# A change to a kernel

A Trainium2 kernel in raw Bass. Each change is traced through the code before it is run; then its result is given, and at the end why.

## The inputs

The reference program's inputs, by name, type and shape:

~~~text
L0_attn_hidden_states: float32 [1, 1024, 256]
L0_attn_ln1_w: float32 [256]
L0_attn_W_in: float32 [256, 770]
L0_attn_conv_w: float32 [4, 512]
L0_attn_conv_b: float32 [512]
L0_attn_dt_bias: float32 [2]
L0_attn_A_log: float32 [2]
L0_attn_D: float32 [2]
L0_attn_norm_w: float32 [256]
L0_attn_W_out: float32 [256, 256]
L0_attn_ln2_w: float32 [256]
L0_attn_w1: float32 [256, 1024]
L0_attn_w3: float32 [256, 1024]
L0_attn_w2: float32 [1024, 256]
L0_ffn_factors: float32 [8, 256, 256]
L0_ffn_bias: float32 [256]
L1_attn_W_Q: float32 [32, 256, 64]
L1_attn_W_K: float32 [8, 256, 64]
L1_attn_W_V: float32 [8, 256, 64]
L1_attn_W_O: float32 [8, 64, 256]
L1_ffn_gate_w: float32 [8, 256]
L1_ffn_w1: float32 [8, 704, 256]
L1_ffn_w3: float32 [8, 704, 256]
L1_ffn_w2: float32 [8, 256, 704]
~~~

## The kernel

This version passes the check below. Parts that the changes do not touch are left out, as marked.

~~~python
from contextlib import ExitStack
import numpy as np
import concourse.bass as bass
from concourse import mybir
F32 = mybir.dt.float32
BF16 = mybir.dt.bfloat16
I32 = mybir.dt.int32
U32 = mybir.dt.uint32
ALU = mybir.AluOpType
ACT = mybir.ActivationFunctionType
AX_X = mybir.AxisListType.X
P = 128
T = 1024
TT = T // P
D = 256
KD = D // P
GT = 4
GROUPS = TT // GT
GW = GT * P
EPS = 1e-5
H_SSD = 2
N_IN = 770
CONV_BLOCKS = 4
TAPS = 4
FF = 1024
FB = FF // P
# ... lines 27 to 33 left out
I = 704
# ... lines 35 to 40 left out
C_LN1, C_NORM, C_LN2, C_CONVW, C_CONVB, C_DTB, C_ALOG, C_D = 0, 2, 4, 6, 22, 26, 28, 30
N_SMALL = 32
C_IDENT, C_LE, C_GT, C_LT, C_ONES, C_NEGS, C_NEGA, C_IOTA = 0, 128, 256, 384, 512, 640, 768, 896
N_CONST = C_IOTA + 24
def build(nc, x_in, small_in, const_in, w_in, w_out, f_w13, f_w2, factors, ffn_bias, wq, wk, wv, wo,
# ... lines 46 to 48 left out
    with ExitStack() as ctx:
        def sb(name, cols, dt=F32):
            return ctx.enter_context(nc.sbuf_tensor(name, [P, cols], dt))
        def sem(name):
            return ctx.enter_context(nc.semaphore(name))
# ... lines 54 to 64 left out
        win_sb = view(early, at, KD, N_IN); at += KD * N_IN
# ... lines 66 to 68 left out
        yg = view(early, at, KD, T); at += KD * T
        xpad = view(early, at, CONV_BLOCKS, T + TAPS - 1); ffn_a = [view(early, at, FB, GW)]
        at += CONV_BLOCKS * (T + TAPS - 1)
        cv = view(early, at, CONV_BLOCKS, T); ffn_a.append(view(early, at, FB, GW))
# ... lines 73 to 83 left out
        wout_sb = view(mid, at, KD, D); at += KD * D
        tok = view(mid, at, 2, 2 * P); at += 4 * P
        ddx = view(mid, at, 2, H_SSD * P); at += 4 * P
        ramp = view(mid, at, 2, H_SSD * P); at += 4 * P
        decays = view(mid, at, 2, 4 * P); at += 8 * P
        mt = view(mid, at, 2, H_SSD * P); at += 4 * P
        ce = view(mid, at, 2, H_SSD * P); at += 4 * P
# ... lines 91 to 98 left out
        xn_t = sb("xn", TT * D); xn = view(xn_t, 0, TT, D)
        hh_t = sb("hh", TT * D); hh = view(hh_t, 0, TT, D)
        hT_t = sb("hT", KD * T); hT = view(hT_t, 0, KD, T)
# ... lines 102 to 116 left out
        cst = sb("cst", N_CONST)
        ident, le_m, gt_m, lt_m, ones = (cst[:, c:c + P] for c in (C_IDENT, C_LE, C_GT, C_LT, C_ONES))
        iota = cst[:, C_IOTA:C_IOTA + 24]
        small = sb("small", N_SMALL)
        bias_sb = sb("bias_sb", D)
        gate_t = sb("gate_sb", KD * E); gate_sb = view(gate_t, 0, KD, E)
        ident_b = sb("ident_b", P, BF16)
        neg_s = sb("neg_s", H_SSD * P, BF16)
        neg_a = sb("neg_a", P, BF16)
        stats_t = sb("stats", TT * 6); stats = view(stats_t, 0, TT, 6)
        mv_t = sb("mv", TT * 2); mv = view(mv_t, 0, TT, 2)
        veps = sb("veps", TT); rstd = sb("rstd", TT)
        veps2 = sb("veps2", TT); rstd2 = sb("rstd2", TT)
        mhalf = sb("mhalf", TT)
        zero = sb("zero", D)
        dts_t = sb("dts", 10 * TT * H_SSD)
        dts = [view(dts_t, i * TT * H_SSD, TT, H_SSD) for i in range(10)]
# ... lines 134 to 143 left out
        top_i_t = sb("top_i", TT * 8, U32); top_i = view(top_i_t, 0, TT, 8)
        slot_i_t = sb("slot_i", TOP * TT, U32); slot_i = view(slot_i_t, 0, TOP, TT)
        ecmp = view(bias_sb, 0, 24, E)
        eid_f = sb("eid_f", 24)
# ... lines 148 to 153 stand in the diff
            "factors_loaded", "wq_loaded", "kv_loaded", "wo_loaded", "gate_loaded"))
        s_e13, s_e2 = sem("expert_w13_loaded"), sem("expert_w2_loaded")
        s_zeroed, s_zerodma = sem("zero_set"), sem("slots_cleared")
        s_cbf = sem("bf16_constants")
        s_pool0 = sem("pool_constants")
        s_var, s_rstd, s_hh, s_tr, s_hT = (sem(n) for n in (
            "variance", "rstd", "normalised", "transposed", "feature_major"))
        s_var2, s_rstd2 = sem("variance2"), sem("rstd2")
        s_proj, s_evac, s_conv, s_xbc = (sem(n) for n in ("in_proj", "in_evac", "conv_tap", "conv_silu"))
        s_dtp, s_dtv, s_dta = sem("dt_proj"), sem("dt_vector"), sem("dt_scalar")
        s_decp, s_dec, s_dd = sem("decay_sum"), sem("decay_exp"), sem("decay_dt")
        s_ramp, s_front_tr, s_front_seg, s_front_g = (sem(n) for n in (
            "ramp", "chunk_transposed", "segments", "bc_product"))
        s_tok, s_exp, s_mt, s_ce, s_ddx = (sem(n) for n in ("chunk_tokens", "decays", "mt", "ce", "ddx"))
        s_y, s_st, s_state, s_yg, s_sq, s_ss = (sem(n) for n in (
            "y_sum", "state_sum", "state", "y_gated", "y_squared", "square_sum"))
        s_yv, s_yr = sem("y_variance"), sem("y_rstd")
        s_wn = sem("wout_scaled")
        s_mo, s_r2 = sem("mixer_out"), sem("mixer_residual")
        s_xr = sem("x_plus_residual")
        s_gu, s_sg, s_fa, s_fo, s_x1 = (sem(n) for n in (
            "ffn_gate_up", "ffn_silu", "ffn_act", "ffn_out", "x1"))
        s_fsum, s_wqsum = sem("factors_summed"), sem("wq_summed")
        s_xb, s_mx, s_x2 = sem("x_plus_bias"), sem("mixing"), sem("x2")
        s_qkv, s_qa, s_qd = sem("qkv"), sem("qkv_scalar"), sem("qkv_vector")
        s_sc, s_max, s_pr, s_pt, s_pta, s_ptd, s_pv = (sem(n) for n in (
            "scores", "row_max", "probs", "probs_transposed", "pT_scalar", "pT_vector", "attended"))
        s_zn, s_zt, s_zT, s_ao, s_x3 = (sem(n) for n in (
            "z_normalised", "z_transposed", "zT", "attn_out", "x3"))
        s_lg, s_rv, s_ra, s_cnt = sem("logits"), sem("router_vector"), sem("router_scalar"), sem("counts")
        s_slots, s_scat = sem("slots"), sem("scattered")
        s_xs = [sem(f"slot_tile_loaded{b}") for b in range(2)]
        s_ext, s_exT, s_eg, s_eu, s_esg, s_ea = (sem(n) for n in (
            "slot_tile_transposed", "slot_tile_T", "expert_gate", "expert_up", "expert_silu", "expert_act"))
        s_eat, s_eaa, s_ead, s_ey, s_eyc = (sem(n) for n in (
            "act_transposed", "act_T_scalar", "act_T_vector", "expert_y", "expert_y_copied"))
        s_eys = [sem(f"expert_y_stored{b}") for b in range(2)]
        s_gath = sem("gathered")
        s_fin, s_out = sem("final"), sem("stored")
        s_dve, s_act, s_pool = sem("vector_chain"), sem("scalar_chain"), sem("pool_chain")
        def qkv_dst(q):
            g, j = divmod(q, 12)
            if j < 4:
                return qT[:, j, g * GW:(g + 1) * GW], float(DH) ** -0.5
            if j < 8:
                return kT[:, j - 4, g * GW:(g + 1) * GW], 1.0
# ... lines 200 to 214 stand in the diff
            sp.dma_start(wq_sb, wq).then_inc(s_wq, 16)
            sp.dma_start(fw13, f_w13).then_inc(s_ffnw, 16)
            sp.dma_start(fw2, f_w2.rearrange("(f p) n -> p f n", p=P)).then_inc(s_ffnw, 16)
            sp.dma_start(bias_sb[:, :], ffn_bias).then_inc(s_gate, 16)
            sp.dma_start(gate_sb, gate).then_inc(s_gate, 16)
            sp.wait_ge(s_zeroed, 1)
            for i in range(TILES_MAX):
                sp.dma_start(slots_in[i * P:(i + 1) * P, :], zero[:, :]).then_inc(s_zerodma, 16)
            sp.wait_ge(s_r2, TT)
            sp.dma_start(wk_sb, wk).then_inc(s_kv, 16)
            sp.dma_start(wv_sb, wv).then_inc(s_kv, 16)
            sp.wait_ge(s_x1, TT)
            sp.dma_start(wo_sb, wo.rearrange("(c p) n -> p c n", p=P)).then_inc(s_wo, 16)
            sp.wait_ge(s_qa, GROUPS * 6)
            sp.wait_ge(s_qd, GROUPS * 6)
            for e in range(E):
                sp.dma_start(ew1[:, e], m_w1[:, e]).then_inc(s_e13, 16)
                sp.dma_start(ew3[:, e], m_w3[:, e]).then_inc(s_e13, 16)
            sp.wait_ge(s_x3, TT)
            for e in range(E):
                sp.dma_start(ew2[:, e, 0:(IB - 1) * D], m_w2[:, e]).then_inc(s_e2, 16)
            sp.dma_start(mid[0:ILAST, :].rearrange("p (e r) -> p e r", e=E)[:, :, (IB - 1) * D:],
                         m_w2t).then_inc(s_e2, 16)
            def load_slots(i, b):
                sp.dma_start(xs[:, b], slots_in[bass.ts(i, P), :]).then_inc(s_xs[b], 16)
            sp.wait_ge(s_scat, TOP * TT * 16)
            for b in range(2):
                load_slots(b, b)
            with sp.Fori(0, LAST // 2 - 1) as j:
                for b in range(2):
                    sp.wait_ge(s_ext, 2 * j + b + 1)
                    load_slots(2 * j + b + 2, b)
            sp.wait_ge(s_ext, LAST - 1)
            load_slots(LAST, 0)
            for t in range(TT):
                sp.wait_ge(s_fin, t + 1)
                sp.dma_start(out[t * P:(t + 1) * P, :], x[:, t, :]).then_inc(s_out, 16)
            sp.wait_ge(s_out, TT * 16)
        @block.gpsimd
        def _(pool):
            n_pool = [0]
            def link(ins):
                n_pool[0] += 1
                ins.then_inc(s_pool, 1)
                pool.wait_ge(s_pool, n_pool[0])
            nc.gpsimd.memset(mhalf[:, :], -0.5).then_inc(s_pool0, 1)
# ... lines 261 to 277 stand in the diff
            nc.gpsimd.tensor_scalar(fac_sb[:, 0], fac_sb[:, 0], float(1.0 / np.sqrt(RANK)), None,
                                    ALU.mult).then_inc(s_fsum, 1)
            for c in range(TT):
                b = c % 2
                if c == 0:
# ... lines 283 to 292 stand in the diff
                if c >= 2:
# ... lines 294 to 328 stand in the diff
            for t in range(TT):
                for k in range(TOP):
                    nc.gpsimd.indirect_dma_start(
                        out=slots_in, out_offset=bass.IndirectOffsetOnAxis(ap=slot_i[:, k, t:t + 1], axis=0),
                        in_=hh[:, t, :], in_offset=None).then_inc(s_scat, 16)
# ... lines 334 to 336 left out
            for t in range(TT):
                for k, dst in enumerate((xn, hh)):
                    nc.gpsimd.indirect_dma_start(
                        out=dst[:, t, :], out_offset=None, in_=slots_out,
                        in_offset=bass.IndirectOffsetOnAxis(ap=slot_i[:, k, t:t + 1], axis=0)).then_inc(s_gath, 16)
        @block.scalar
        def _(act):
            n_act = [0]
            def link(ins):
# ... lines 346 to 367 stand in the diff
                    last = nc.scalar.activation(zs[:, fb, g * GW:(g + 1) * GW], bank, ACT.Silu)
                else:
                    c = fb - 2
                    nc.scalar.copy(xpad[:, c, TAPS - 1 + g * GW:TAPS - 1 + (g + 1) * GW], bank)
                    last = nc.scalar.activation(
                        cv[:, c, g * GW:(g + 1) * GW], bank, ACT.Identity,
# ... lines 374 to 389 stand in the diff
                act.wait_ge(s_yg, c + 1)
                if c >= 2:
                    act.wait_ge(s_ss, c - 1)
                nc.scalar.activation(sq[:, c % 2].rearrange("p (h l) -> p h l", h=H_SSD),
                                     yg[:, :, c * P:(c + 1) * P], ACT.Square).then_inc(s_sq, 1)
            for c in range(TT):
# ... lines 396 to 398 left out
                    act.wait_ge(s_st, c - 1)
                nc.scalar.copy(tok[:, b], ps[:, 0, 0:2 * P]).then_inc(s_tok, 1)
                act.wait_ge(s_front_seg, c + 1)
                nc.scalar.activation(decays[:, b], ps[:, 2, :], ACT.Exp).then_inc(s_exp, 1)
# ... lines 403 to 417 stand in the diff
            def attend(u):
                i, n = divmod(u, HEADS)
                w = (i + 1) * P
                act.wait_ge(s_max, u + 1)
# ... lines 422 to 426 left out
            def second_half(u):
                i, n = divmod(u, HEADS)
                if i >= 4:
# ... lines 430 to 432 left out
                    nc.scalar.copy(pT[:, u % 2, 512:(i + 1) * P], ps[:, 5, 0:(i - 3) * P]).then_inc(s_pta, 1)
            def z_feature_major(i):
                act.wait_ge(s_zt, i + 1)
                nc.scalar.copy(zT.rearrange("p a b -> p (a b)"), ps[:, 6 + i % 2, :]).then_inc(s_zT, 1)
            for u in range(TT * HEADS + 4):
                if u < TT * HEADS:
                    attend(u)
                if 2 <= u < TT * HEADS + 2:
# ... lines 441 to 447 stand in the diff
                act.wait_ge(s_eg, i + 1)
                act.wait_ge(s_ea, i)
                nc.scalar.activation(eg, ps[:, 0:2, 0:IH], ACT.Silu).then_inc(s_esg, 1)
            def expert_aT(i, b):
                act.wait_ge(s_eat, i + 1)
                nc.scalar.copy(eaT[:, b, 0:4, :].rearrange("p a b -> p (a b)"), ps[:, 4, :]).then_inc(s_eaa, 1)
            def expert_y(i, b, first=False):
# ... lines 455 to 457 left out
                nc.scalar.copy(ey[:, b], ps[:, 6, 0:D]).then_inc(s_eyc, 1)
# ... lines 459 to 474 left out
        def _(dve):
            n_dve = [0]
            def link(ins):
                n_dve[0] += 1
                ins.then_inc(s_dve, 1)
                dve.wait_ge(s_dve, n_dve[0])
            V = nc.vector
            def variances(ph, src, g):
                for t in range(g * GT, (g + 1) * GT):
                    if ph == PH_FFN:
                        dve.wait_ge(s_r2, t + 1)
                    elif ph == PH_FAC:
                        dve.wait_ge(s_x1, t + 1)
                    elif ph == PH_ATT:
                        dve.wait_ge(s_x2, t + 1)
                    elif ph == PH_MOE:
                        dve.wait_ge(s_x3, t + 1)
                    ins = V.bn_stats(stats[:, t, :], src[:, t, :])
                link(ins)
                for t in range(g * GT, (g + 1) * GT):
                    ins = V.bn_aggr(mv[:, t, :], stats[:, t, :])
                link(ins)
                c = slice(g * GT, (g + 1) * GT)
                if ph == PH_FFN:
                    link(V.tensor_tensor(veps2[:, c], mv[:, c, 0], mv[:, c, 0], ALU.mult))
                    V.scalar_tensor_tensor(veps[:, c], mv[:, c, 1], EPS, veps2[:, c], ALU.add,
                                           ALU.add).then_inc(s_var, 1)
                else:
                    V.tensor_scalar(veps[:, c], mv[:, c, 1], EPS, None, ALU.add).then_inc(s_var, 1)
            def normalise(ph, src, g):
                dve.wait_ge(s_rstd, GROUPS * ph + g + 1)
                for t in range(g * GT, (g + 1) * GT):
                    if ph > 0:
                        dve.wait_ge(s_tr, GROUPS * (ph - 1) + g + 1)
                    if ph == PH_FFN:
                        V.tensor_scalar(hh[:, t, :], src[:, t, :], rstd[:, t:t + 1], None,
                                        ALU.mult).then_inc(s_hh, 1)
# ... lines 512 to 539 stand in the diff
                V.tensor_scalar(wout_sb[:, k, :], wout_sb[:, k, :], small[:, C_NORM + k:C_NORM + k + 1], None,
                                ALU.mult).then_inc(s_wn, 1)
            def row(c):
                return small[:, c:c + H_SSD].unsqueeze(1).broadcast_to([P, TT, H_SSD])
            dve.wait_ge(s_dtp, 1)
            link(V.tensor_tensor(dts[6], ps[:, 6, 64:64 + TT * H_SSD].rearrange("p (t h) -> p t h", h=H_SSD),
# ... lines 546 to 563 stand in the diff
            link(V.tensor_scalar(dts[7], dts[4], -1.0, None, ALU.add))
            link(V.tensor_scalar(dts[8], dts[7], 0.0, None, ALU.is_equal))
            link(V.tensor_tensor(dts[7], dts[7], dts[8], ALU.add))
            link(V.reciprocal(dts[9], dts[7]))
            dve.wait_ge(s_dta, 3)
            link(V.tensor_tensor(dts[9], dts[9], dts[5], ALU.mult))
            link(V.tensor_tensor(dts[9], dts[9], dts[8], ALU.add))
            link(V.tensor_tensor(dts[9], dts[9], dts[3], ALU.mult))
            V.scalar_tensor_tensor(dts_t[:, 0:16], dts_t[:, 96:112], 0.0, dts_t[:, 144:160], ALU.max,
                                   ALU.add).then_inc(s_dtv, 1)
            dve.wait_ge(s_dtv, 3)
# ... lines 575 to 580 stand in the diff
                b = c % 2
                dve.wait_ge(s_front_g, c + 1)
                dve.wait_ge(s_exp, c + 1)
                if c >= 2:
                    dve.wait_ge(s_y, c - 1)
                for h in range(H_SSD):
                    last = V.scalar_tensor_tensor(
                        mt[:, b, h * P:(h + 1) * P], ps[:, 1, h * P:(h + 1) * P], dts[0][:, c, h:h + 1],
                        decays[:, b, h * P:(h + 1) * P], ALU.mult, ALU.mult)
                last.then_inc(s_mt, 1)
            masked(0)
            for c in range(TT):
                b = c % 2
                if c < TT - 1:
                    masked(c + 1)
                    dve.wait_ge(s_st, c + 1)
                    for h in range(H_SSD):
                        if c == 0:
                            last = V.tensor_copy(state[:, 1, h], ps[:, 5, h * P:(h + 1) * P])
                        else:
                            dve.wait_ge(s_state, c)
                            last = V.scalar_tensor_tensor(state[:, 1 - b, h], state[:, b, h], dec[:, 1, c, h:h + 1],
                                                          ps[:, 5, h * P:(h + 1) * P], ALU.mult, ALU.add)
                    last.then_inc(s_state, 1)
                dve.wait_ge(s_y, c + 1)
                for h in range(H_SSD):
                    ins = V.scalar_tensor_tensor(
                        yg[:, h, c * P:(c + 1) * P], cv[:, 0, c * P:(c + 1) * P], small[:, C_D + h:C_D + h + 1],
                        ps[:, 3 + b, h * P:(h + 1) * P], ALU.mult, ALU.add)
                link(ins)
                V.tensor_tensor(yg[:, :, c * P:(c + 1) * P], yg[:, :, c * P:(c + 1) * P],
                                zs[:, :, c * P:(c + 1) * P], ALU.mult).then_inc(s_yg, 1)
# ... lines 613 to 648 stand in the diff
                V.tensor_scalar(dst, ps[:, 2 + q % 6, :], scale, None, ALU.mult).then_inc(s_qd, 1)
            def row_max(u):
                w = (u // HEADS + 1) * P
                dve.wait_ge(s_sc, u + 1)
# ... lines 653 to 660 left out
            def z_normalise(i):
# ... lines 662 to 666 left out
                V.tensor_tensor(zn.rearrange("p (n d) -> p n d", n=HEADS),
                                ps[:, 6 + i % 2, :].rearrange("p (n d) -> p n d", n=HEADS),
                                pinv[:, i * HEADS:(i + 1) * HEADS].unsqueeze(2).broadcast_to([P, HEADS, DH]),
                                ALU.mult).then_inc(s_zn, 1)
            def add_attention(i):
                dve.wait_ge(s_ao, i + 1)
                V.tensor_tensor(x[:, i, :], x[:, i, :], ps[:, 6 + i % 2, 0:D], ALU.add).then_inc(s_x3, 1)
# ... lines 674 to 691 left out
            V.tensor_tensor(rt[0], logits, over_e(rs[0]), ALU.subtract).then_inc(s_rv, 1)
# ... lines 693 to 709 left out
            V.tensor_tensor(rt[5], rt[3], rt[4], ALU.add).then_inc(s_rv, 1)
# ... lines 711 to 739 left out
            def expert_act(i, b):
                dve.wait_ge(s_esg, i + 1)
                dve.wait_ge(s_eu, i + 1)
                V.tensor_tensor(ea[:, b].rearrange("p (a c) -> p a c", a=2), eg, ps[:, 2:4, 0:IH],
                                ALU.mult).then_inc(s_ea, 1)
# ... lines 745 to 765 left out
            for t in range(TT):
                dve.wait_ge(s_gath, TOP * TT * 16)
                link(V.scalar_tensor_tensor(x[:, t, :], xn[:, t, :], rs[7][:, t:t + 1], x[:, t, :],
                                            ALU.mult, ALU.add))
                V.scalar_tensor_tensor(x[:, t, :], hh[:, t, :], rs[8][:, t:t + 1], x[:, t, :],
                                       ALU.mult, ALU.add).then_inc(s_fin, 1)
# ... lines 772 to 805 stand in the diff
            mm(ps[:, 6, 16:32], ones, da, start=True, stop=True).then_inc(s_decp, 1)
            def front(c):
# ... lines 808 to 813 stand in the diff
                    pe.wait_ge(s_tok, c)
                for k in range(2):
                    last = nc.tensor.transpose(ps[:, 0, k * P:(k + 1) * P], cv[:, k, cols], ident)
                last.then_inc(s_front_tr, 1)
                pe.wait_ge(s_ramp, c + 1)
                if c >= 1:
                    pe.wait_ge(s_exp, c)
                rmp = ramp[:, c % 2]
                mm(ps[:, 2, 0:2 * P], gt_m, rmp, start=True, stop=False)
                mm(ps[:, 2, 0:2 * P], ident_b[:, :], neg_s[:, :], start=False, stop=True)
                mm(ps[:, 2, 2 * P:4 * P], ones, rmp, start=True, stop=True).then_inc(s_front_seg, 1)
                if c >= 1:
                    pe.wait_ge(s_mt, c)
                mm(ps[:, 1, 0:2 * P], cv[:, 1, cols], cv[:, 2:4, cols], start=True, stop=True).then_inc(s_front_g, 1)
            def back(c):
# ... lines 829 to 831 left out
                if c < TT - 1:
                    pe.wait_ge(s_ddx, c + 1)
                    mm(ps[:, 5, 0:2 * P], tok[:, b, P:2 * P], ddx[:, b], start=True, stop=True).then_inc(s_st, 1)
# ... lines 835 to 838 left out
                if c:
                    pe.wait_ge(s_ce, c)
# ... lines 841 to 856 left out
                    square_sum(c - 1)
            square_sum(TT - 1)
            pe.wait_ge(s_wn, KD)
            for t in range(TT):
# ... lines 861 to 872 stand in the diff
                    q = g * FB + f
                    if q >= 2:
                        pe.wait_ge(s_fa, q - 1)
                    for w in range(2):
                        for k in range(KD):
# ... lines 878 to 883 stand in the diff
                    pe.wait_ge(s_fa, (g + 1) * FB)
                    for f in range(FB):
# ... lines 886 to 911 stand in the diff
                    bank = ps[:, 2 + q % 6, :]
                    if j < 8:
                        w = wq_sum if j < 4 else wk_sb
                        last = mm(bank, w[:, k, (j % 4) * P:(j % 4 + 1) * P], hT[:, k, g * GW:(g + 1) * GW],
                                  start=(k == 0), stop=(k == KD - 1))
                    else:
                        t = g * GT + j - 8
                        last = mm(bank, hT[:, k, t * P:(t + 1) * P], wv_sb[:, k, :],
                                  start=(k == 0), stop=(k == KD - 1))
                last.then_inc(s_qkv, 1)
            pe.wait_ge(s_qa, GROUPS * 6)
            pe.wait_ge(s_qd, GROUPS * 6)
# ... lines 924 to 962 left out
            def attention_out(i):
                pe.wait_ge(s_zT, i + 1)
                for c in range(QB):
                    last = mm(ps[:, 6 + i % 2, 0:D], zT[:, c, :], wo_sb[:, c, :], start=(c == 0), stop=(c == QB - 1))
                last.then_inc(s_ao, 1)
            pe.wait_ge(s_wo, 16)
            for u in range(TT * HEADS + 6):
# ... lines 970 to 973 left out
                if u >= HEADS and u % HEADS == 3:
                    z_transposed(u // HEADS - 1)
                if u >= HEADS and u % HEADS == 5:
# ... lines 977 to 983 stand in the diff
                    pe.wait_ge(s_hT, GROUPS * PH_MOE + t // GT + 1)
                for k in range(KD):
                    last = mm(ps[:, 2, t * E:(t + 1) * E], hT[:, k, t * P:(t + 1) * P], gate_sb[:, k, :],
# ... lines 987 to 990 left out
            mm(ps[:, 3, 0:TT * E], lt_m, chosen, start=True, stop=True)
            mm(ps[:, 3, TT * E:2 * TT * E], ones, chosen, start=True, stop=True).then_inc(s_cnt, 1)
# ... lines 993 to 997 left out
            def expert_up(i, b):
                e = nc.tensor.value_load(eid[0:1, bass.ds(i, 1)], min_val=0, max_val=E - 1)
                pe.wait_ge(s_exT, i + 1)
                for w, (weights, done) in enumerate(((ew1, s_eg), (ew3, s_eu))):
# ... lines 1002 to 1006 left out
                    last.then_inc(done, 1)
# ... lines 1008 to 1062 left out
def kernel(**inputs):
# ... lines 1064 to 1070 left out
    small = np.concatenate(
# ... lines 1072 to 1105 left out
    for name, v in data.items():
        v = np.ascontiguousarray(v)
        arrays[name] = v
        args.append(nc.dram_tensor(name, v.shape, mybir.dt.from_np(v.dtype), kind="ExternalInput").ap())
# ... lines 1110 to 1113 left out
~~~

## The check

Each version is built for the chip and then run in the instruction-level simulator with its race detector on. The run must end, and the outputs must be finite and agree with the reference within bounds. A version can fail by a data race, a semaphore race, a deadlock, NaN or inf, wrong values, a read of memory that it has not written, or a refusal by the build. The simulator fills memory that was never written with NaN and refuses most reads of bytes that still belong to an earlier tile. The race detector takes semaphore waits and drains, with what follows from them, as order. Queue order serves between TensorE's matmuls and transposes, except in the row-tile case below; on another engine it does not order a compute instruction's write after an earlier compute instruction's read, whatever the distance. It also counts as data races, when nothing orders them, two engines on one PSUM bank and 32-partition quadrant, reads included; two matmuls from different row tiles of one tiling mode into one bank and quadrant; and two Pool instructions in which different Q7 cores both read or both write the same 16 partitions, the cores being counted from each operand's start partition. A wait on an engine's compute instruction covers its earlier compute instructions. Most reads of SBUF or PSUM bytes last written under another tensor's name are refused, padding included.

## Change 1, to the kernel above

~~~diff
--- before.py
+++ after.py
@@ -148,6 +148,7 @@
         eid = sb("eid", 24, I32)
         ps = ctx.enter_context(nc.psum_tensor("ps", [P, 8, 512], F32))
         s_x = [sem(f"x_loaded{g}") for g in range(GROUPS)]
+        s_ident = sem("identity_loaded")
         s_small, s_const, s_win, s_mixw, s_ffnw = (sem(n) for n in (
             "small_loaded", "const_loaded", "win_loaded", "wout_loaded", "ffnw_loaded"))
         s_fac, s_wq, s_kv, s_wo, s_gate = (sem(n) for n in (
@@ -200,15 +201,14 @@
             return v_sb[:, g * GT + j - 8, :], 1.0
         block = ctx.enter_context(nc.Block())
         PH_MIX, PH_FFN, PH_FAC, PH_ATT, PH_MOE = range(5)
+        IN_FILLS = [(g, fb) for g in range(GROUPS) for fb in range(2, 6)] + [(g, fb) for g in range(GROUPS)
+                                                                            for fb in range(2)]
         LAST = TILES_MAX - 1
         @block.sync
         def _(sp):
             xv = x_in.rearrange("(t p) d -> p t d", p=P)
             for g in range(GROUPS):
                 sp.dma_start(x[:, g * GT:(g + 1) * GT, :], xv[:, g * GT:(g + 1) * GT, :]).then_inc(s_x[g], 16)
-                if g == 0:
-                    sp.dma_start(cst[:, :], const_in).then_inc(s_const, 16)
-                    sp.dma_start(small[:, :], small_in).then_inc(s_small, 16)
             sp.dma_start(win_sb, w_in.rearrange("(k p) n -> p k n", p=P)).then_inc(s_win, 16)
             sp.dma_start(wout_sb, w_out.rearrange("(k p) n -> p k n", p=P)).then_inc(s_mixw, 16)
             sp.dma_start(fac_sb, factors).then_inc(s_fac, 16)
@@ -261,17 +261,20 @@
             nc.gpsimd.memset(zero[:, :], 0.0).then_inc(s_zeroed, 1)
             nc.gpsimd.memset(xpad[:, :, 0:TAPS - 1], 0.0).then_inc(s_pool0, 1)
             pool.wait_ge(s_pool0, 2)
-            def rstds(ph):
-                for g in range(GROUPS):
-                    n = GROUPS * ph + g + 1
-                    pool.wait_ge(s_var, n)
-                    c = slice(g * GT, (g + 1) * GT)
-                    nc.gpsimd.tensor_tensor(rstd[:, c], veps[:, c], mhalf[:, c], ALU.pow).then_inc(s_rstd, 1)
-                    if ph == PH_MIX:
-                        pool.wait_ge(s_var2, g + 1)
-                        nc.gpsimd.tensor_tensor(rstd2[:, c], veps2[:, c], mhalf[:, c],
-                                                ALU.pow).then_inc(s_rstd2, 1)
-            rstds(PH_MIX)
+            def by_head(a):
+                return a.rearrange("p (h l) -> p h l", h=H_SSD)
+            def along(a):
+                return a.unsqueeze(2).broadcast_to([P, H_SSD, P])
+            def rstds(ph, g):
+                pool.wait_ge(s_var, GROUPS * ph + g + 1)
+                c = slice(g * GT, (g + 1) * GT)
+                nc.gpsimd.tensor_tensor(rstd[:, c], veps[:, c], mhalf[:, c], ALU.pow).then_inc(s_rstd, 1)
+                if ph == PH_MIX:
+                    pool.wait_ge(s_var2, g + 1)
+                    nc.gpsimd.tensor_tensor(rstd2[:, c], veps2[:, c], mhalf[:, c],
+                                            ALU.pow).then_inc(s_rstd2, 1)
+            for g in range(GROUPS):
+                rstds(PH_MIX, g)
             pool.wait_ge(s_fac, 16)
             for r in range(1, RANK):
                 link(nc.gpsimd.tensor_tensor(fac_sb[:, 0], fac_sb[:, 0], fac_sb[:, r], ALU.add))
@@ -283,10 +286,8 @@
                     pool.wait_ge(s_dtv, 4)
                 if c >= 2:
                     pool.wait_ge(s_front_seg, c - 1)
-                for h in range(H_SSD):
-                    last = nc.gpsimd.tensor_scalar(ramp[:, b, h * P:(h + 1) * P], le_m, dts[1][:, c, h:h + 1],
-                                                   None, ALU.mult)
-                last.then_inc(s_ramp, 1)
+                nc.gpsimd.tensor_tensor(by_head(ramp[:, b]), le_m.unsqueeze(1).broadcast_to([P, H_SSD, P]),
+                                        along(dts[1][:, c, :]), ALU.mult).then_inc(s_ramp, 1)
                 if c == 0:
                     pool.wait_ge(s_dd, 1)
                 pool.wait_ge(s_tok, c + 1)
@@ -294,35 +295,34 @@
                     pool.wait_ge(s_y, c - 1)
                     pool.wait_ge(s_st, c - 1)
                 if c < TT - 1:
-                    for h in range(H_SSD):
-                        last = nc.gpsimd.tensor_scalar(ddx[:, b, h * P:(h + 1) * P], tok[:, b, 0:P],
-                                                       dts[2][:, c, h:h + 1], None, ALU.mult)
-                    last.then_inc(s_ddx, 1)
+                    nc.gpsimd.tensor_tensor(by_head(ddx[:, b]), tok[:, b, 0:P].unsqueeze(1).broadcast_to([P, H_SSD, P]),
+                                            along(dts[2][:, c, :]), ALU.mult).then_inc(s_ddx, 1)
                 if c > 0:
                     pool.wait_ge(s_exp, c + 1)
-                    nc.gpsimd.tensor_tensor(ce[:, b].rearrange("p (h l) -> p h l", h=H_SSD),
-                                            cv[:, 2:4, c * P:(c + 1) * P],
-                                            decays[:, b, 2 * P:].rearrange("p (h l) -> p h l", h=H_SSD),
-                                            ALU.mult).then_inc(s_ce, 1)
+                    nc.gpsimd.tensor_tensor(by_head(ce[:, b]), cv[:, 2:4, c * P:(c + 1) * P],
+                                            by_head(decays[:, b, 2 * P:]), ALU.mult).then_inc(s_ce, 1)
             pool.wait_ge(s_yv, 1)
             nc.gpsimd.tensor_tensor(rstd2[:, :], veps2[:, :], mhalf[:, :], ALU.pow).then_inc(s_yr, 1)
+            for g in range(GROUPS):
+                rstds(PH_FFN, g)
+            for t in range(TT):
+                pool.wait_ge(s_r2, t + 1)
+                nc.gpsimd.tensor_tensor(x[:, t, :], x[:, t, :], xn[:, t, :], ALU.add).then_inc(s_xr, 1)
             pool.wait_ge(s_wq, 16)
             for r in range(1, QH):
                 ins = nc.gpsimd.tensor_tensor(wq_sb[:, 0], wq_sb[:, 0], wq_sb[:, r], ALU.add)
                 if r < QH - 1:
                     link(ins)
             ins.then_inc(s_wqsum, 1)
-            rstds(PH_FFN)
-            for t in range(TT):
-                pool.wait_ge(s_r2, t + 1)
-                nc.gpsimd.tensor_tensor(x[:, t, :], x[:, t, :], xn[:, t, :], ALU.add).then_inc(s_xr, 1)
-            rstds(PH_FAC)
             pool.wait_ge(s_gate, 32)
-            for t in range(TT):
-                pool.wait_ge(s_hh, TT * PH_FAC + t + 1)
-                nc.gpsimd.tensor_tensor(x[:, t, :], x[:, t, :], bias_sb[:, :], ALU.add).then_inc(s_xb, 1)
-            rstds(PH_ATT)
-            rstds(PH_MOE)
+            for g in range(GROUPS):
+                rstds(PH_FAC, g)
+                for t in range(g * GT, (g + 1) * GT):
+                    pool.wait_ge(s_hh, TT * PH_FAC + t + 1)
+                    nc.gpsimd.tensor_tensor(x[:, t, :], x[:, t, :], bias_sb[:, :], ALU.add).then_inc(s_xb, 1)
+            for ph in (PH_ATT, PH_MOE):
+                for g in range(GROUPS):
+                    rstds(ph, g)
             pool.wait_ge(s_zerodma, TILES_MAX * 16)
             pool.wait_ge(s_slots, 1)
             pool.wait_ge(s_hh, TT * PH_MOE + TT)
@@ -346,22 +346,25 @@
                 n_act[0] += 1
                 ins.then_inc(s_act, 1)
                 act.wait_ge(s_act, n_act[0])
-            def feature_major(ph, scale_col=None):
-                for g in range(GROUPS):
-                    act.wait_ge(s_tr, GROUPS * ph + g + 1)
-                    for k in range(KD):
-                        dst = hT[:, k, g * GW:(g + 1) * GW]
-                        if scale_col is None:
-                            last = nc.scalar.copy(dst, ps[:, k, :])
-                        else:
-                            last = nc.scalar.activation(dst, ps[:, k, :], ACT.Copy,
-                                                        scale=small[:, scale_col + k:scale_col + k + 1])
-                    last.then_inc(s_hT, 1)
+            def feature_major(ph, g, scale_col=None):
+                act.wait_ge(s_tr, GROUPS * ph + g + 1)
+                for k in range(KD):
+                    dst = hT[:, k, g * GW:(g + 1) * GW]
+                    if scale_col is None:
+                        last = nc.scalar.copy(dst, ps[:, k, :])
+                    else:
+                        last = nc.scalar.activation(dst, ps[:, k, :], ACT.Copy,
+                                                    scale=small[:, scale_col + k:scale_col + k + 1])
+                last.then_inc(s_hT, 1)
+            act.dma_start(cst[:, 0:P], const_in[:, 0:P]).then_inc(s_ident, 16)
+            act.dma_start(small[:, :], small_in).then_inc(s_small, 16)
+            act.dma_start(cst[:, P:], const_in[:, P:]).then_inc(s_const, 16)
             act.wait_ge(s_small, 16)
             act.wait_ge(s_pool0, 2)
-            feature_major(PH_MIX, C_LN1)
-            for q in range(GROUPS * 6):
-                g, fb = divmod(q, 6)
+            feature_major(PH_MIX, 0, C_LN1)
+            feature_major(PH_MIX, 1, C_LN1)
+            def projected(q):
+                g, fb = IN_FILLS[q]
                 act.wait_ge(s_proj, q + 1)
                 bank = ps[:, 2 + q % 4, :]
                 if fb < 2:
@@ -374,16 +377,24 @@
                         scale=small[:, C_CONVW + 4 * c + 3:C_CONVW + 4 * c + 4],
                         bias=small[:, C_CONVB + c:C_CONVB + c + 1])
                 last.then_inc(s_evac, 1)
-            for g in range(GROUPS):
+            def convolved(g):
                 for c in range(CONV_BLOCKS):
                     act.wait_ge(s_conv, g * 12 + 8 + c + 1)
                     a = cv[:, c, g * GW:(g + 1) * GW]
                     nc.scalar.activation(a, a, ACT.Silu).then_inc(s_xbc, 1)
+            for q in range(CONV_BLOCKS):
+                projected(q)
             act.wait_ge(s_dtv, 1)
             nc.scalar.activation(dts[3], dts[3], ACT.Exp).then_inc(s_dta, 1)
             nc.scalar.activation(ea_log[:, :], small[:, C_ALOG:C_ALOG + H_SSD], ACT.Exp).then_inc(s_dta, 1)
+            for q in range(CONV_BLOCKS, 2 * CONV_BLOCKS):
+                projected(q)
             act.wait_ge(s_dtv, 2)
             nc.scalar.activation(dts[5], dts[4], ACT.Ln).then_inc(s_dta, 1)
+            convolved(0)
+            for q in range(2 * CONV_BLOCKS, len(IN_FILLS)):
+                projected(q)
+            convolved(1)
             act.wait_ge(s_decp, 1)
             nc.scalar.activation(dec_t[:, :], ps[:, 6, 0:2 * TT * H_SSD], ACT.Exp).then_inc(s_dec, 1)
             def squares(c):
@@ -403,15 +414,20 @@
                 if c >= 1:
                     squares(c - 1)
             squares(TT - 1)
-            feature_major(PH_FFN, C_LN2)
+            feature_major(PH_FFN, 0, C_LN2)
             for q in range(GROUPS * FB):
+                if q == FB:
+                    feature_major(PH_FFN, 1, C_LN2)
                 act.wait_ge(s_gu, q + 1)
                 if q >= 2:
                     act.wait_ge(s_fa, q - 1)
                 nc.scalar.activation(sgate[q % 2], ps[:, 2 + q % 2, :], ACT.Silu).then_inc(s_sg, 1)
-            feature_major(PH_FAC)
-            feature_major(PH_ATT)
+            for g in range(GROUPS):
+                feature_major(PH_FAC, g)
+            feature_major(PH_ATT, 0)
             for q in range(0, GROUPS * 12, 2):
+                if q == 10:
+                    feature_major(PH_ATT, 1)
                 act.wait_ge(s_qkv, q + 1)
                 dst, scale = qkv_dst(q)
                 nc.scalar.activation(dst, ps[:, 2 + q % 6, :], ACT.Copy, scale=scale).then_inc(s_qa, 1)
@@ -441,7 +457,8 @@
                     second_half(u - 2)
                 if u >= HEADS and u % HEADS == 3:
                     z_feature_major(u // HEADS - 1)
-            feature_major(PH_MOE)
+            for g in range(GROUPS):
+                feature_major(PH_MOE, g)
             act.wait_ge(s_rv, 1)
             nc.scalar.activation(rt[1], rt[0], ACT.Exp).then_inc(s_ra, 1)
             def expert_silu(i):
@@ -512,28 +529,30 @@
                     else:
                         V.tensor_scalar(hh[:, t, :], src[:, t, :], mv[:, t, 0:1], rstd[:, t:t + 1],
                                         ALU.subtract, ALU.mult).then_inc(s_hh, 1)
+            for g in range(GROUPS):
+                dve.wait_ge(s_x[g], 16)
+                variances(PH_MIX, x, g)
+            for g in range(GROUPS):
+                c = slice(g * GT, (g + 1) * GT)
+                dve.wait_ge(s_rstd, g + 1)
+                link(V.tensor_tensor(veps2[:, c], rstd[:, c], rstd[:, c], ALU.mult))
+                link(V.tensor_tensor(veps2[:, c], veps2[:, c], mv[:, c, 1], ALU.mult))
+                V.tensor_scalar(veps2[:, c], veps2[:, c], EPS, None, ALU.add).then_inc(s_var2, 1)
+            for g in range(GROUPS):
+                c = slice(g * GT, (g + 1) * GT)
+                dve.wait_ge(s_rstd2, g + 1)
+                link(V.tensor_tensor(rstd2[:, c], rstd2[:, c], rstd[:, c], ALU.mult))
+                for t in range(g * GT, (g + 1) * GT):
+                    V.tensor_scalar(hh[:, t, :], x[:, t, :], mv[:, t, 0:1], rstd2[:, t:t + 1],
+                                    ALU.subtract, ALU.mult).then_inc(s_hh, 1)
+            for t in range(TT):
+                V.tensor_scalar(xn[:, t, :], x[:, t, :], mv[:, t, 0:1], rstd[:, t:t + 1],
+                                ALU.subtract, ALU.mult)
             dve.wait_ge(s_const, 16)
             V.tensor_copy(ident_b[:, :], ident)
             for h in range(H_SSD):
                 V.tensor_copy(neg_s[:, h * P:(h + 1) * P], cst[:, C_NEGS:C_NEGS + P])
             V.tensor_copy(neg_a[:, :], cst[:, C_NEGA:C_NEGA + P]).then_inc(s_cbf, 1)
-            for g in range(GROUPS):
-                dve.wait_ge(s_x[g], 16)
-                variances(PH_MIX, x, g)
-            for g in range(GROUPS):
-                c = slice(g * GT, (g + 1) * GT)
-                dve.wait_ge(s_rstd, g + 1)
-                link(V.tensor_tensor(veps2[:, c], rstd[:, c], rstd[:, c], ALU.mult))
-                link(V.tensor_tensor(veps2[:, c], veps2[:, c], mv[:, c, 1], ALU.mult))
-                V.tensor_scalar(veps2[:, c], veps2[:, c], EPS, None, ALU.add).then_inc(s_var2, 1)
-                for t in range(g * GT, (g + 1) * GT):
-                    V.tensor_scalar(xn[:, t, :], x[:, t, :], mv[:, t, 0:1], rstd[:, t:t + 1],
-                                    ALU.subtract, ALU.mult)
-                dve.wait_ge(s_rstd2, g + 1)
-                link(V.tensor_tensor(rstd2[:, c], rstd2[:, c], rstd[:, c], ALU.mult))
-                for t in range(g * GT, (g + 1) * GT):
-                    V.tensor_scalar(hh[:, t, :], x[:, t, :], mv[:, t, 0:1], rstd2[:, t:t + 1],
-                                    ALU.subtract, ALU.mult).then_inc(s_hh, 1)
             dve.wait_ge(s_small, 16)
             dve.wait_ge(s_mixw, 16)
             for k in range(KD):
@@ -546,18 +565,17 @@
                                  row(C_DTB), ALU.add))
             V.scalar_tensor_tensor(dts_t[:, 48:64], dts_t[:, 96:112], -1.0, dts_t[:, 96:112], ALU.mult,
                                    ALU.min).then_inc(s_dtv, 1)
-            n = 0
-            for g in range(GROUPS):
-                dve.wait_ge(s_evac, g * 6 + 6)
+            def convolve(g):
+                dve.wait_ge(s_evac, (g + 1) * CONV_BLOCKS)
                 for k in range(TAPS - 1):
                     for c in range(CONV_BLOCKS):
                         if k:
-                            dve.wait_ge(s_conv, n - CONV_BLOCKS + 1)
+                            dve.wait_ge(s_conv, (g * (TAPS - 1) + k - 1) * CONV_BLOCKS + c + 1)
                         a = cv[:, c, g * GW:(g + 1) * GW]
                         V.scalar_tensor_tensor(a, xpad[:, c, k + g * GW:k + (g + 1) * GW],
                                                small[:, C_CONVW + 4 * c + k:C_CONVW + 4 * c + k + 1], a,
                                                ALU.mult, ALU.add).then_inc(s_conv, 1)
-                        n += 1
+            convolve(0)
             dve.wait_ge(s_dta, 1)
             V.tensor_scalar(dts[4], dts[3], 1.0, None, ALU.add).then_inc(s_dtv, 1)
             dve.wait_ge(s_dtv, 2)
@@ -575,6 +593,7 @@
             link(V.tensor_scalar(ea_log[:, :], ea_log[:, :], -1.0, None, ALU.mult))
             V.tensor_tensor(dts[1], dts[0], ea_log[:, :].unsqueeze(1).broadcast_to([P, TT, H_SSD]),
                             ALU.mult).then_inc(s_dtv, 1)
+            convolve(1)
             dve.wait_ge(s_dec, 1)
             V.tensor_tensor(dts[2], dec[:, 0], dts[0], ALU.mult).then_inc(s_dd, 1)
             def masked(c):
@@ -613,36 +632,42 @@
             dve.wait_ge(s_ss, TT)
             V.tensor_scalar(veps2[:, :], ps[:, 7, 0:TT], 1.0 / D, EPS, ALU.mult, ALU.add).then_inc(s_yv, 1)
             dve.wait_ge(s_yr, 1)
-            for t in range(TT):
-                dve.wait_ge(s_mo, t + 1)
-                V.scalar_tensor_tensor(xn[:, t, :], ps[:, t % 2, 0:D], rstd2[:, t:t + 1], xn[:, t, :],
-                                       ALU.mult, ALU.add).then_inc(s_r2, 1)
-            for g in range(GROUPS):
-                variances(PH_FFN, xn, g)
-            for g in range(GROUPS):
-                normalise(PH_FFN, xn, g)
-            for g in range(GROUPS):
+            def mixer_residual(g):
+                for t in range(g * GT, (g + 1) * GT):
+                    dve.wait_ge(s_mo, t + 1)
+                    V.scalar_tensor_tensor(xn[:, t, :], ps[:, 5 + t % 2, 0:D], rstd2[:, t:t + 1], xn[:, t, :],
+                                           ALU.mult, ALU.add).then_inc(s_r2, 1)
+            def swiglu(g):
                 for f in range(FB):
                     q = g * FB + f
                     dve.wait_ge(s_sg, q + 1)
                     V.tensor_tensor(ffn_a[g][:, f, :], sgate[q % 2], ps[:, 4 + q % 2, :],
                                     ALU.mult).then_inc(s_fa, 1)
+            def residual(g, ready, base, done):
                 for t in range(g * GT, (g + 1) * GT):
-                    dve.wait_ge(s_fo, t + 1)
-                    dve.wait_ge(s_xr, t + 1)
-                    V.tensor_tensor(x[:, t, :], x[:, t, :], ps[:, 6 + t % 2, 0:D], ALU.add).then_inc(s_x1, 1)
-            for g in range(GROUPS):
-                variances(PH_FAC, x, g)
-            for g in range(GROUPS):
-                normalise(PH_FAC, x, g)
-            for t in range(TT):
-                dve.wait_ge(s_mx, t + 1)
-                dve.wait_ge(s_xb, t + 1)
-                V.tensor_tensor(x[:, t, :], x[:, t, :], ps[:, 6 + t % 2, 0:D], ALU.add).then_inc(s_x2, 1)
-            for g in range(GROUPS):
-                variances(PH_ATT, x, g)
-            for g in range(GROUPS):
-                normalise(PH_ATT, x, g)
+                    dve.wait_ge(ready, t + 1)
+                    dve.wait_ge(base, t + 1)
+                    V.tensor_tensor(x[:, t, :], x[:, t, :], ps[:, 6 + t % 2, 0:D], ALU.add).then_inc(done, 1)
+            mixer_residual(0)
+            variances(PH_FFN, xn, 0)
+            mixer_residual(1)
+            normalise(PH_FFN, xn, 0)
+            variances(PH_FFN, xn, 1)
+            normalise(PH_FFN, xn, 1)
+            swiglu(0)
+            residual(0, s_fo, s_xr, s_x1)
+            variances(PH_FAC, x, 0)
+            normalise(PH_FAC, x, 0)
+            swiglu(1)
+            residual(1, s_fo, s_xr, s_x1)
+            variances(PH_FAC, x, 1)
+            normalise(PH_FAC, x, 1)
+            residual(0, s_mx, s_xb, s_x2)
+            variances(PH_ATT, x, 0)
+            normalise(PH_ATT, x, 0)
+            residual(1, s_mx, s_xb, s_x2)
+            variances(PH_ATT, x, 1)
+            normalise(PH_ATT, x, 1)
             for q in range(1, GROUPS * 12, 2):
                 dve.wait_ge(s_qkv, q + 1)
                 dst, scale = qkv_dst(q)
@@ -772,34 +797,35 @@
         @block.tensor
         def _(pe):
             mm = nc.tensor.matmul
-            def transposes(ph):
-                for g in range(GROUPS):
-                    if ph or g:
-                        pe.wait_ge(s_hT, GROUPS * ph + g)
-                    for t in range(g * GT, (g + 1) * GT):
-                        pe.wait_ge(s_hh, TT * ph + t + 1)
+            def transposes(ph, g):
+                if ph or g:
+                    pe.wait_ge(s_hT, GROUPS * ph + g)
+                for t in range(g * GT, (g + 1) * GT):
+                    pe.wait_ge(s_hh, TT * ph + t + 1)
+                    for k in range(KD):
+                        last = nc.tensor.transpose(ps[:, k, (t % GT) * P:(t % GT + 1) * P],
+                                                   hh[:, t, k * P:(k + 1) * P], ident)
+                last.then_inc(s_tr, 1)
+            pe.wait_ge(s_ident, 16)
+            transposes(PH_MIX, 0)
+            transposes(PH_MIX, 1)
+            pe.wait_ge(s_const, 16)
+            pe.wait_ge(s_win, 16)
+            for q, (g, fb) in enumerate(IN_FILLS):
+                if q < 2 * CONV_BLOCKS and q % CONV_BLOCKS == 0:
+                    pe.wait_ge(s_hT, g + 1)
+                if q == CONV_BLOCKS:
+                    for t in range(TT):
                         for k in range(KD):
-                            last = nc.tensor.transpose(ps[:, k, (t % GT) * P:(t % GT + 1) * P],
-                                                       hh[:, t, k * P:(k + 1) * P], ident)
-                    last.then_inc(s_tr, 1)
-            pe.wait_ge(s_const, 16)
-            transposes(PH_MIX)
-            pe.wait_ge(s_win, 16)
-            for g in range(GROUPS):
-                pe.wait_ge(s_hT, g + 1)
-                for fb in range(6):
-                    q = g * 6 + fb
-                    if q >= 4:
-                        pe.wait_ge(s_evac, q - 3)
-                    for k in range(KD):
-                        last = mm(ps[:, 2 + q % 4, :], win_sb[:, k, fb * P:(fb + 1) * P],
-                                  hT[:, k, g * GW:(g + 1) * GW], start=(k == 0), stop=(k == KD - 1))
-                    last.then_inc(s_proj, 1)
-                for t in range(g * GT, (g + 1) * GT):
-                    for k in range(KD):
-                        last = mm(ps[:, 6, 64 + H_SSD * t:64 + H_SSD * (t + 1)], hT[:, k, t * P:(t + 1) * P],
-                                  win_sb[:, k, 6 * P:], start=(k == 0), stop=(k == KD - 1))
-            last.then_inc(s_dtp, 1)
+                            last = mm(ps[:, 6, 64 + H_SSD * t:64 + H_SSD * (t + 1)], hT[:, k, t * P:(t + 1) * P],
+                                      win_sb[:, k, 6 * P:], start=(k == 0), stop=(k == KD - 1))
+                    last.then_inc(s_dtp, 1)
+                if q >= 4:
+                    pe.wait_ge(s_evac, q - 3)
+                for k in range(KD):
+                    last = mm(ps[:, 2 + q % 4, :], win_sb[:, k, fb * P:(fb + 1) * P],
+                              hT[:, k, g * GW:(g + 1) * GW], start=(k == 0), stop=(k == KD - 1))
+                last.then_inc(s_proj, 1)
             pe.wait_ge(s_dtv, 4)
             da = dts_t[:, 16:32]
             mm(ps[:, 6, 0:16], gt_m, da, start=True, stop=True)
@@ -808,6 +834,7 @@
                 cols = slice(c * P, (c + 1) * P)
                 if c == 0:
                     pe.wait_ge(s_cbf, 1)
+                    pe.wait_ge(s_evac, len(IN_FILLS))
                 if c in (0, GT):
                     pe.wait_ge(s_xbc, (c // GT + 1) * CONV_BLOCKS)
                 if c >= 1:
@@ -861,12 +888,12 @@
                 if t >= 2:
                     pe.wait_ge(s_r2, t - 1)
                 for k in range(KD):
-                    last = mm(ps[:, t % 2, 0:D], yg[:, k, t * P:(t + 1) * P], wout_sb[:, k, :],
+                    last = mm(ps[:, 5 + t % 2, 0:D], yg[:, k, t * P:(t + 1) * P], wout_sb[:, k, :],
                               start=(k == 0), stop=(k == KD - 1))
                 last.then_inc(s_mo, 1)
+            transposes(PH_FFN, 0)
+            pe.wait_ge(s_ffnw, 32)
             pe.wait_ge(s_r2, TT)
-            transposes(PH_FFN)
-            pe.wait_ge(s_ffnw, 32)
             for g in range(GROUPS):
                 pe.wait_ge(s_hT, GROUPS * PH_FFN + g + 1)
                 for f in range(FB):
@@ -878,6 +905,7 @@
                             last = mm(ps[:, 2 + 2 * w + q % 2, :], fw13[:, w, k, f * P:(f + 1) * P],
                                       hT[:, k, g * GW:(g + 1) * GW], start=(k == 0), stop=(k == KD - 1))
                     last.then_inc(s_gu, 1)
+                transposes(*((PH_FFN, 1) if g == 0 else (PH_FAC, 0)))
                 for t in range(g * GT, (g + 1) * GT):
                     if t >= 2:
                         pe.wait_ge(s_x1, t - 1)
@@ -886,26 +914,28 @@
                         last = mm(ps[:, 6 + t % 2, 0:D], ffn_a[g][:, f, (t % GT) * P:(t % GT + 1) * P],
                                   fw2[:, f, :], start=(f == 0), stop=(f == FB - 1))
                     last.then_inc(s_fo, 1)
-            transposes(PH_FAC)
             pe.wait_ge(s_fsum, 1)
             for t in range(TT):
+                if t == GT:
+                    transposes(PH_FAC, 1)
                 if t % GT == 0:
                     pe.wait_ge(s_hT, GROUPS * PH_FAC + t // GT + 1)
-                pe.wait_ge(s_x1, TT)
-                if t >= 2:
-                    pe.wait_ge(s_x2, t - 1)
+                pe.wait_ge(*((s_x1, TT - 1 + t) if t < 2 else (s_x2, t - 1)))
                 for k in range(KD):
                     last = mm(ps[:, 6 + t % 2, 0:D], hT[:, k, t * P:(t + 1) * P], mixed_w[:, k, :],
                               start=(k == 0), stop=(k == KD - 1))
                 last.then_inc(s_mx, 1)
-            transposes(PH_ATT)
+            transposes(PH_ATT, 0)
             pe.wait_ge(s_wqsum, 1)
             pe.wait_ge(s_kv, 32)
-            pe.wait_ge(s_x2, TT)
             for q in range(GROUPS * 12):
                 g, j = divmod(q, 12)
+                if q == 9:
+                    transposes(PH_ATT, 1)
                 if j == 0:
                     pe.wait_ge(s_hT, GROUPS * PH_ATT + g + 1)
+                if q == 4:
+                    pe.wait_ge(s_x2, TT)
                 if q >= 6:
                     pe.wait_ge(s_qd if q % 2 else s_qa, (q - 6) // 2 + 1)
                 for k in range(KD):
@@ -977,7 +1007,8 @@
                     attention_out(u // HEADS - 1)
                 if 3 <= u < TT * HEADS + 3:
                     attended(u - 3)
-            transposes(PH_MOE)
+            for g in range(GROUPS):
+                transposes(PH_MOE, g)
             pe.wait_ge(s_gate, 32)
             for t in range(TT):
                 if t % GT == 0:
~~~

### Trace

1. Hunks in order.
- New semaphore `s_ident`.
- `IN_FILLS`, 12 pairs: (0,2..5), (1,2..5), then (0,0), (0,1), (1,0), (1,1). SP loses the `cst` and `small` loads.
- Pool: `rstds` per group; `ramp` and `ddx` as one broadcast `tensor_tensor` each; `PH_FFN` work precedes the `wq` sum; `PH_FAC` bias adds go per group.
- ACT: issues three DMAs, `cst[:, 0:P]` (`s_ident`), `small`, `cst[:, P:]` (`s_const`); fills, convolution, FFN and QKV evacuations reordered.
- DVE: `hh` before `xn`; constant copies after both; `convolve(g)` split; FFN to ATT phases interleaved by group.
- PE: `transposes(ph, g)`; fills by `IN_FILLS`, dt sums at q=4; an `s_evac` wait in `front`; mixer banks 5 and 6; FFN, mixing and QKV interleaved.

2. Fills. PE q=0 waits `s_hT` 1, q=4 waits `s_hT` 2 and runs the dt sums into bank 6, then `s_evac` 1. Fills use banks 2..5, with `s_evac` q-3 freeing each; q=11 waits 8. ACT takes `projected(0..3)`, then waits `s_dtv` 1, which needs `s_dtp`, issued before PE's q=4 evacuation wait. No cycle appears there.

3. Convolution. `convolve(0)` waits `s_evac` 4, and q=0..3 are group 0's conv blocks; `convolve(1)` waits 8. Its wait `(g*3+k-1)*4+c+1` equals the old `n-3`: g=1, k=2, c=3 gives 20. Group 0 reads xpad columns up to 513 (2+511), inside the three zeros plus 512 values. ACT's `convolved(0)` waits `s_conv` 9..12, after `s_dta` 3; DVE reaches `convolve(0)` before waiting `s_dta` 1. DVE gets `s_dtv` 4 without `convolve(1)`, so PE's `s_dtv` 4 is reachable. Closed.

4. Is bank 2 free at `front(0)`? `s_xbc` 4 now comes before ACT's q=8..11 evacuations, so it would not cover them. The added `pe.wait_ge(s_evac, len(IN_FILLS))` does, and it also orders `zs` before DVE's read through `s_y`.

5. Constants. ACT issues:
`act.dma_start(cst[:, 0:P], const_in[:, 0:P]).then_inc(s_ident, 16)` and later `act.dma_start(cst[:, P:], const_in[:, P:]).then_inc(s_const, 16)`.
`ident` is `cst[:, 0:128]`, wholly in the first DMA. Who waits on `s_ident`? PE does, by `pe.wait_ge(s_ident, 16)`. DVE runs `dve.wait_ge(s_const, 16)` and then `V.tensor_copy(ident_b[:, :], ident)`.

6. Does DVE learn of `s_ident` indirectly? Its waits before that copy are `s_x[g]`, `s_rstd`, `s_rstd2` and its own links. `s_rstd` and `s_rstd2` come from Pool, which by then has waited on `s_pool0`, `s_var` and `s_var2`. No PE increment is waited on by either; the first PE semaphore on DVE is `s_dtp`, after the copies. ACT increments are not waited on either.

7. Could the one queue order the two DMAs? The Trainium skill's DMA page says completion is not FIFO per issuing engine, and that a dependent access needs the first DMA's own completion semaphore. `s_const` 16 says only that columns 128 onward have landed. So the write of `cst[:, 0:128]` and DVE's read of it have no order. In the version before, one DMA with `s_const` covered all of `cst`. The finding stands: a data race on SBUF. Timing would usually have the identity landed, but the detector goes by order.

8. Other constant readers. Pool's `le_m` is in the second DMA and follows DVE's `s_const` wait through `s_dtv` 4. PE waits `s_const` itself before `gt_m` and `ones`. ACT and DVE both wait `s_small`.

9. Pool operands. `dts[1][:, c, :]` is [128,2], unsqueezed to [128,2,1] and broadcast to [128,2,128]; `by_head(ramp[:, b])` is [128,2,128]. All are SBUF with matching partitions. `ramp` reuse keeps `s_front_seg` c-1, `ddx` keeps `s_st` c-1. Closed.

10. Mixer. t=0 writes bank 5, t=1 bank 6; t=2 waits `s_r2` 1. Bank 5's last state read precedes `s_yg` 8, hence `s_sq` 8, which `square_sum(7)` consumes in part-hidden lines. Banks 0 and 1 are free for `transposes(PH_FFN, 0)`. `pe.wait_ge(s_r2, TT)` precedes gate-up use of bank 5.

11. FFN order. DVE: residual 0, variances 0 (`s_var` 3), residual 1, normalise 0 (`s_rstd` 3), group 1, `swiglu(0)`. PE after q=7 transposes FFN group 1 with `s_hT` 3 and `s_hh` 16, both reachable. ACT at q=8 waits `s_tr` 4, from that transpose. DVE's `normalise(PH_FAC, 0)` needs `s_rstd` 5 and `s_tr` 3; Pool needs `s_wq`, `s_gate` and `s_var` 5. PE's q=10 waits `s_fa` 9, after that normalisation. No cycle.

12. Mixing. t=0 waits `s_x1` 7, covering bank 6's reader t=6; t=1 waits 8 for bank 7; t=2 waits `s_x2` 1. At t=4 the FAC group 1 transposes need `s_hT` 5 and `s_hh` 24, which DVE makes before `residual(0, s_mx, ...)`. Pool adds the bias to `x[t]` only after `s_hh` 17+t. Closed.

13. QKV. q=0..3 use banks 2..5, free since `s_fa` 16; q=4 takes bank 6 after `s_x2` 8. q=6 waits `s_qa` 1, q=7 `s_qd` 1; DVE reaches its copies after `normalise(PH_ATT, 1)`, needing `s_tr` 6. At q=9 PE transposes group 1 with `s_hT` 7; ACT, having taken q=8, waits `s_tr` 8 at q=10. q=12 waits `s_hT` 8. Closed.

14. Ranking. The waits form no visible cycle, and the bank moves are covered. The unordered identity read in step 6 is present on every schedule and is met early. The remaining doubt is whether the detector counts a later DMA's semaphore on one queue as covering an earlier DMA. The forecast is a data race between ACT's first `cst` DMA and DVE's copy into `ident_b`.

Verdict before the run: it fails with a data race (chance of passing: 24 in 100).

### Result

The version passed the check.

## Why change 1 passed

A near version failed with a data race:

~~~text
PsumBankConflict: PSUM bank conflict (core 0): PE WRITE(ps) and the earlier Activation READ(ps) both use PSUM bank 2, partitions 0-31, and nothing orders them: the earlier instruction is Activation instruction #31 and engine PE is only synchronized with Activation instructions through #30.
Prior Instruction I-469 : ACT Activation wait:S[in_proj]>=9 out=[dt.float32@early_set+9732:[[22528, 128], [1, 512]]] in=[dt.float32@ps_set+1024:[[4096, 128], [1, 512]], 0, 1, 0] func=ActivationFunctionType.Silu  update:S[in_evac]++1
[cut]
~~~

From that version to this one:

~~~diff
--- before.py
+++ after.py
@@ -423,8 +423,10 @@
                     act.wait_ge(s_fa, q - 1)
                 nc.scalar.activation(sgate[q % 2], ps[:, 2 + q % 2, :], ACT.Silu).then_inc(s_sg, 1)
-            for ph in (PH_FAC, PH_ATT):
-                for g in range(GROUPS):
-                    feature_major(ph, g)
+            for g in range(GROUPS):
+                feature_major(PH_FAC, g)
+            feature_major(PH_ATT, 0)
             for q in range(0, GROUPS * 12, 2):
+                if q == 10:
+                    feature_major(PH_ATT, 1)
                 act.wait_ge(s_qkv, q + 1)
                 dst, scale = qkv_dst(q)
@@ -833,4 +835,5 @@
                 if c == 0:
                     pe.wait_ge(s_cbf, 1)
+                    pe.wait_ge(s_evac, len(IN_FILLS))
                 if c in (0, GT):
                     pe.wait_ge(s_xbc, (c // GT + 1) * CONV_BLOCKS)
@@ -928,5 +931,5 @@
             for q in range(GROUPS * 12):
                 g, j = divmod(q, 12)
-                if q == 12:
+                if q == 9:
                     transposes(PH_ATT, 1)
                 if j == 0:
~~~

The easiest break is PSUM bank 2. `IN_FILLS` puts the `zs` fills last, and ACT runs `convolved(0)` before `for q in range(2 * CONV_BLOCKS, len(IN_FILLS))`. So `s_xbc` 4, on which PE's `front(0)` waits, no longer covers fills 8 to 11.

The near version shows this. Its ACT read is a Silu waiting `S[in_proj]>=9`, which is q=8, group 0, fb=0, bank 2+8%4=2. PE was synchronised through ACT instruction #30. Counting three DMAs, 4 copies for `hT`, 16 for fills 0 to 7, 3 for `s_dta` and 4 for `convolved(0)` gives 30, so #31 is that Silu. The PE write is likely `mm(ps[:, 2, 0:2 * P], gt_m, ...)` in `front(0)`. This version adds `pe.wait_ge(s_evac, len(IN_FILLS))`, 12, before it. The rule, two engines on one bank and quadrant need an order, comes from the check and the message, and the Trainium skill's PSUM page makes it a hardware error.

The split `cst` load also holds. Both DMAs go out on ACT's queue with 128 partitions, so k=16. By the skill's DMA page each engine's semaphore increment lands after every earlier write from that engine, so `s_const` 16 covers columns 0 to 127 too. That the detector credits the order for this reason is likely; no message says it.

The trace in hindsight. Step 7 went wrong. It quoted "completion is not FIFO per issuing engine" and concluded that "`s_const` 16 says only that columns 128 onward have landed". It never worked out k for the two transfers. The page's counterexample is a later k=1 DMA, which says nothing about 15 other engines. Here `cst[:, 0:P]` and `cst[:, P:]` both span 128 partitions, so all 16 engines carry both, and the strongly ordered increment of the second follows the first's data on each. The printed slices and `P = 128` show this.

Step 6 is right that DVE has no path from `s_ident`; it needs none. Step 14 therefore called a race present on every schedule that is not there, though it did name the doubt that decided the case. Step 4 found the real risk, bank 2, and closed it with the correct line.

To carry over. When one load is split into two DMAs on the same HWDGE queue, work out k for each before calling a wait on the second alone a race: a later k=16 DMA's full count covers earlier writes on all 16 engines, a k=1 DMA's does not. When evacuations are moved behind another step, check that the wait guarding the bank's next writer still covers them.
